# A change to a kernel

A Trainium2 kernel in Tile for eight cores. Each change is traced through the code before it is run; then its result is given, and at the end why.

## The inputs

From the reference program:

~~~python
kernel_name = 'mk_early_fusion_d1_tok_img1024_r4_0d92e9'
~~~

The reference program's inputs, by name, type and shape, before any split over the cores:

~~~text
x: bfloat16 [32, 3, 96, 96]
txt: bfloat16 [32, 77, 256]
L0_tok_ln1_g: bfloat16 [768]
L0_tok_ln1_b: bfloat16 [768]
L0_tok_W_proj: bfloat16 [768, 256]
L0_tok_b_proj: bfloat16 [256]
L0_tok_ln2_g: bfloat16 [256]
L0_tok_ln2_b: bfloat16 [256]
L0_tok_cls_token: bfloat16 [1, 1, 256]
L0_tok_pos_emb: bfloat16 [1, 37, 256]
L0_attn_Wq: bfloat16 [256, 256]
L0_attn_Wk: bfloat16 [256, 256]
L0_attn_Wv: bfloat16 [256, 256]
L0_attn_Wf1: bfloat16 [256, 32]
L0_attn_Wf2: bfloat16 [32, 256]
L0_attn_Wbeta: bfloat16 [256, 8]
L0_attn_Wog1: bfloat16 [256, 32]
L0_attn_Wog2: bfloat16 [32, 256]
L0_attn_norm_w: bfloat16 [256]
L0_attn_Wo: bfloat16 [256, 256]
L0_ffn_phi_w: bfloat16 [2048, 256]
L0_ffn_phi_b: bfloat16 [2048]
L0_ffn_expert_w: bfloat16 [64, 256, 256]
L0_ffn_expert_b: bfloat16 [64, 256]
~~~

## The kernel

This version passes the check below.

~~~python
import numpy as np
import ml_dtypes
import concourse.bass as bass
from concourse import mybir
from concourse.kernels.custom_comms.mesh import (
    tile_mesh_allgather_device,
    tile_mesh_alltoall_device,
)
BF = mybir.dt.bfloat16
F32 = mybir.dt.float32
U16 = mybir.dt.uint16
A = mybir.AluOpType
AF = mybir.ActivationFunctionType
GROUPS = [list(range(8))]
NT = 114
DBG = None
def input_shard_spec():
    ax = ("core_a", "core_b", "hbm")
    return {
        "x": (ax, None, None, None),
        "txt": (ax, None, None),
        "L0_ffn_expert_w": (ax, None, None),
        "L0_ffn_expert_b": (ax, None),
    }
def host_consts():
    p = np.arange(128)
    ident = np.eye(128)
    blk = (p[:, None] // 32 == p[None, :] // 32).astype(np.float64)
    blkm = blk / 32.0
    indp = (p[:, None] % 32 == p[None, :] % 32).astype(np.float64)
    indn = (p[:, None] // 32 == np.arange(4)[None, :]).astype(np.float64)
    id32 = (p[:, None] % 32 == np.arange(32)[None, :]).astype(np.float64)
    ones = np.ones((128, 128))
    perm = np.zeros((128, 128))
    for row in range(NT):
        tok = row + 1 if row < 36 else (0 if row == 36 else row)
        perm[row, tok] = 1.0
    cb = np.concatenate([ident, blk, blkm, indp, indn, id32, ones, perm], axis=1)
    s = (p % 16)[:, None]
    t = (np.arange(32) % 16)[None, :]
    lt = s < t
    same = [(s >> k) == (t >> k) for k in range(5)]
    ma = lt & same[1]
    mb = lt & same[2] & ~same[1]
    mc = lt & same[3] & ~same[2]
    md = lt & ~same[3]
    mq = (s <= np.arange(16)[None, :])
    cm = np.concatenate([ma, mb, mc, md, mq], axis=1).astype(np.uint16) * 0xFFFF
    cu = np.zeros((NT, 143))
    for tok in range(NT):
        c, t_ = divmod(tok, 16)
        if t_ <= 7:
            cu[tok, c * 17:c * 17 + 17] -= 1.0
            if c >= 1:
                cu[tok, 136 + c - 1] -= 1.0
        elif c < 7:
            cu[tok, 136 + c] -= 1.0
        cu[tok, c * 17 + 1 + t_:c * 17 + 17] += 1.0
    return cb.astype(ml_dtypes.bfloat16), cm.astype(np.uint16), cu.astype(np.float32)
def kernel(tc, ins, outs):
    nc = tc.nc
    pin = [True]
    class Ordered:
        def __init__(self, eng):
            self.eng = eng
        def __getattr__(self, name):
            f = getattr(self.eng, name)
            def call(*a, **k):
                ins = f(*a, **k)
                if pin[0]:
                    tc.keep_in_program_order(ins)
                return ins
            return call
    V, S, P, T = Ordered(nc.vector), Ordered(nc.scalar), Ordered(nc.gpsimd), Ordered(nc.tensor)
    out = outs[0][:, :, :]
    ins = {k: v[(slice(None),) * len(v.shape)] for k, v in ins.items()}
    cb_np, cm_np, cu_np = host_consts()
    cb_d = nc.inline_tensor(cb_np, name="cst_bf")
    cm_d = nc.inline_tensor(cm_np, name="cst_mask")
    cu_d = nc.inline_tensor(cu_np, name="cst_cum")
    def mm(o, l, r, start=True, stop=True):
        return T.matmul(o, l, r, start=start, stop=stop)
    tab = [None]
    def chain(ins):
        if tab[0] is not None:
            tc.add_manual_dep(ins.ins, tab[0].ins.name,
                              mybir.DependencyInfo(mybir.DependencyClass.NoSync, mybir.DependencyReason.DATA),
                              reason="table order")
        tab[0] = ins
        return ins
    def act(o, i, f, **k):
        ins = S.activation(o, i, f, **k)
        return ins if f in (AF.Copy, AF.Square) else chain(ins)
    def table(name):
        chain(S.preload_act_table_set(name))
    def tt(eng, o, a, b, op):
        return eng.tensor_tensor(o, a, b, op)
    TAGS = {"xsq": "bd11", "zt": "lm01", "zc": "rt", "zn": "uw00", "xnp": "re", "xr": "bd10", "gw": "bd00", "wpj": "bd01", "phn": "rtb1", "tcx": "lm10", "hp": "lm00", "pos": "tn001", "ad2": "tn011", "g2": "tn101", "adp": "tn111", "lnk0": "ltq00", "lnk1": "ltq10", "rk0": "tn002", "rk1": "tn012",
            "vc0": "uw10", "vc1": "uw11", "fm": "fm", "gm": "fm", "wk": "tn002", "wq": "tn012", "wv": "tn102", "wo": "tn112",
            "sp": "lm11", "csb": "x00", "txn": "uw01"}
    for h_ in "01":
        for n_, t_ in (("sqk", "sq"), ("pr", "sq"), ("bt", "bt"), ("t2", "bt")):
            TAGS[n_ + h_] = t_ + h_
        for n_ in ("lw0", "kn", "kb", "rt", "re"):
            TAGS[n_ + h_] = n_
        for b_ in "01":
            u_ = h_ + b_
            for n_, t_ in (("lny", "x"), ("bst", "x"), ("x", "x"), ("bs", "z"), ("sa", "uw"), ("z", "lm"), ("mt", "t2_"), ("y", "tn"), ("ysq", "u2"), ("ry", "ltq"), ("un", "u2")):
                for l_ in ("", "1", "2"):
                    TAGS[n_ + u_ + l_] = t_ + u_ + ("1" if t_ == "tn" else "")
    PERSIST = {"cb", "h0", "h1", "phT", "phbf", "eps5"}
    with tc.sbuf_pool(name="w", bufs=1) as wp, tc.psum_pool(name="ps", bufs=7) as pp, tc.psum_pool(name="pw", bufs=1) as pw:
      cur_pool = [None]
      def sb(shape, dt, name):
          pool = wp if name in PERSIST else cur_pool[0]
          return pool.tile(shape, dt, name=name, tag=TAGS.get(name, name))
      ap_cm = tc.sbuf_pool(name="a", bufs=1)
      cur_pool[0] = ap_cm.__enter__()
      if True:
        def bank(dt=F32, n=512):
            return pp.tile([128, n], dt, name="bank", tag="bank")
        table("natural_log_exp_and_others")
        warm_ps = pw.tile([128, 512], F32, name="warm")
        wz = wp.tile([128, 512], BF, name="wz")
        V.memset(wz[:], 0.0)
        def warm(n):
            for _ in range(n):
                mm(warm_ps[:], wz[:, 0:128], wz[:])
        xin = ins["x"]
        xr = sb([112, 2304], BF, "xr")
        wpj = sb([48, 16, 256], BF, "wpj")
        g1 = sb([48, 16], BF, "g1")
        b1 = sb([48, 16], BF, "b1")
        wsrc = ins["L0_tok_W_proj"].rearrange("(p q c) e -> c p q e", p=16, c=3)
        gsrc = ins["L0_tok_ln1_g"].rearrange("(p q c) -> c p q", p=16, c=3)
        bsrc = ins["L0_tok_ln1_b"].rearrange("(p q c) -> c p q", p=16, c=3)
        def ldx(eng, b, c):
            dst = xr[c * 16:c * 16 + 16, b * 576:b * 576 + 576].rearrange("p (h w) -> p h w", h=6)
            eng.dma_start(out=dst, in_=xin[b, c].rearrange("(h p) w -> p h w", p=16))
        gw = sb([112, 8, 260], BF, "gw")
        V.memset(xr[32:64, :], 0.0)
        with nc.allow_non_contiguous_dma("small strided gains"):
            for c in range(3):
                P.dma_start(out=g1[c * 16:c * 16 + 16], in_=gsrc[c])
            for c in range(3):
                nc.sync.dma_start(out=wpj[c * 16:c * 16 + 16], in_=wsrc[c])
            for k in range(9):
                ldx(nc.sync, k // 3, k % 3)
            for c in range(3):
                P.dma_start(out=b1[c * 16:c * 16 + 16], in_=bsrc[c])
            for k in range(9, 12):
                ldx(P, k // 3, k % 3)
        cb = sb([128, cb_np.shape[1]], BF, "cb")
        cm = sb([128, cm_np.shape[1]], U16, "cm")
        cu = sb([NT, 143], F32, "cu")
        nc.sync.dma_start(out=cb[:], in_=cb_d[:, :])
        ident = cb[:, 0:128]
        blk = cb[:, 128:256]
        blkm = cb[:, 256:384]
        indp = cb[:, 384:512]
        indn = cb[:, 512:516]
        id32 = cb[:, 516:548]
        ones = cb[:, 548:676]
        h0 = sb([128, 4, 256], BF, "h0")
        tcx = sb([78, 4, 256], BF, "tcx")
        nc.sync.dma_start(out=tcx[1:78], in_=ins["txt"].rearrange("b t d -> t b d"))
        def ldw(eng, name, key):
            t = sb([128, 2, ins[key].shape[1]], BF, name)
            eng.dma_start(out=t[:], in_=ins[key].rearrange("(k p) e -> p k e", p=128))
            return t
        pos = sb([72, 256], BF, "pos")
        pos0 = sb([1, 256], BF, "pos0")
        cls = sb([1, 256], BF, "cls")
        ad2 = sb([72, 256], BF, "ad2")
        g2 = sb([72, 256], BF, "g2")
        bpj = sb([1, 256], BF, "bpj")
        nc.sync.dma_start(out=bpj[:], in_=ins["L0_tok_b_proj"].unsqueeze(0))
        nc.sync.dma_start(out=pos0[:], in_=ins["L0_tok_pos_emb"][0, 0:1])
        nc.sync.dma_start(out=cls[:], in_=ins["L0_tok_cls_token"][0])
        P.dma_start(out=g2[:], in_=ins["L0_tok_ln2_g"].unsqueeze(0).to_broadcast([72, 256]))
        P.dma_start(out=pos[0:36], in_=ins["L0_tok_pos_emb"][0, 1:37])
        P.dma_start(out=pos[36:72], in_=ins["L0_tok_pos_emb"][0, 1:37])
        P.dma_start(out=ad2[:], in_=ins["L0_tok_ln2_b"].unsqueeze(0).to_broadcast([72, 256]))
        phn = sb([128, 16, 256], BF, "phn")
        nc.sync.dma_start(out=phn[:], in_=ins["L0_ffn_phi_w"].rearrange("(s p) d -> p s d", p=128))
        wf1 = ldw(nc.sync, "wf1", "L0_attn_Wf1")
        wf2 = sb([32, 256], BF, "wf2")
        wo2 = sb([32, 256], BF, "wo2")
        nc.sync.dma_start(out=wf2[:], in_=ins["L0_attn_Wf2"][:, :])
        wk = ldw(nc.sync, "wk", "L0_attn_Wk")
        wbt = ldw(nc.sync, "wbt", "L0_attn_Wbeta")
        nc.sync.dma_start(out=cu[:], in_=cu_d[:, :])
        wq = ldw(nc.sync, "wq", "L0_attn_Wq")
        nc.sync.dma_start(out=cm[:], in_=cm_d[:, :])
        wv = ldw(nc.sync, "wv", "L0_attn_Wv")
        wo1 = ldw(nc.sync, "wo1", "L0_attn_Wog1")
        nc.sync.dma_start(out=wo2[:], in_=ins["L0_attn_Wog2"][:, :])
        wo = ldw(nc.sync, "wo", "L0_attn_Wo")
        nw = sb([128, 2], BF, "nw")
        phb = sb([128, 16], BF, "phb")
        with nc.allow_non_contiguous_dma("small"):
            nc.sync.dma_start(out=nw[:], in_=ins["L0_attn_norm_w"].rearrange("(k p) -> p k", p=128))
            nc.sync.dma_start(out=phb[:], in_=ins["L0_ffn_phi_b"].rearrange("(s p) -> p s", p=128))
        on48 = sb([112, 1], F32, "on48")
        V.memset(on48[:], 1.0)
        eps5 = sb([128, 1], F32, "eps5")
        V.memset(eps5[:], 1e-5)
        epsk = sb([128, 1], F32, "epsk")
        V.memset(epsk[:], 1e-6)
        epsy = sb([128, 1], F32, "epsy")
        V.memset(epsy[:], 4e-6)
        sel = sb([2, 2, 72], BF, "sel")
        xT = sb([128, 2, 512], BF, "xT")
        RTB = [sb([128, 32, 128], BF, f"rtb{hh}") for hh in range(2)]
        V.memset(gw[32:64], 0.0)
        V.memset(gw[:, :, 256:260], 1.0)
        V.memset(xT[:], 0.0)
        g1f = sb([48, 16], F32, "g1f")
        gb = sb([48, 16, 2], BF, "gb")
        V.tensor_copy(g1f[:], g1[:])
        V.tensor_copy(gb[:, :, 1], g1[:])
        def rstd_of(var_ap, n, parts, name):
            l_ = sb([128, n], F32, name + "l")
            r = sb([128, n], F32, name)
            act(l_[0:parts, :], var_ap, AF.Ln, bias=eps5[0:parts])
            act(r[0:parts, :], l_[0:parts, :], AF.Exp, scale=-0.5)
            return r
        def normalise(src, dst, n, groups, name):
            stt_ = sb([128, groups, 6], F32, name + "st")
            mv = sb([128, groups, 2], F32, name + "mv")
            for b in range(groups):
                V.bn_stats(stt_[0:n, b, :], src[0:n, b, :])
            for b in range(groups):
                V.bn_aggr(mv[0:n, b, :], stt_[0:n, b, :])
            rs = rstd_of(mv[0:n, :, 1], groups, n, name + "rs")
            yield
            for b in range(groups):
                V.tensor_scalar(dst[0:n, b, :], src[0:n, b, :], mv[0:n, b, 0:1], rs[0:n, b:b + 1], A.subtract, A.mult)
        warm(9)
        order = [0, 8, 1, 9, 2, 10, 3, 11, 4, 12, 5, 13, 6, 14, 7, 15]
        for n_, q in enumerate(order):
            o = gw[(q // 8) * 64:(q // 8) * 64 + 48, q % 8, 0:256]
            if n_ % 3 < 2:
                V.tensor_scalar(o, wpj[:, q, :], g1f[:, q:q + 1], None, A.mult)
            else:
                act(o, wpj[:, q, :], AF.Copy, scale=g1f[:, q:q + 1])
            if n_ == 7:
                V.tensor_copy(gb[:, :, 0], b1[:])
        row_ps = bank()
        for q in range(16):
            mm(row_ps[0:2, 0:256], gb[:, q, :], wpj[:, q, :], start=(q == 0), stop=False)
        xsq = sb([112, 144, 8], BF, "xsq")
        xs1 = sb([112, 144], F32, "xs1")
        xq3 = xr[:].rearrange("p (t q) -> p t q", q=16)
        for b in range(4):
            bsl = slice(b * 576, b * 576 + 568)
            V.tensor_copy(xr[64:112, bsl], xr[0:48, b * 576 + 8:b * 576 + 576])
        zps = [bank(), bank()]
        for gp in range(2):
            for q in range(8):
                mm(zps[gp][0:72, 0:257], xr[:, gp * 1152 + q:gp * 1152 + 1152:16], gw[:, q, 0:257], start=(q == 0), stop=(q == 7))
        for gp in range(2):
            tsl = slice(gp * 72, gp * 72 + 72)
            tt(V, xsq[:, tsl], xq3[:, tsl, 0:8], xq3[:, tsl, 0:8], A.mult)
            V.tensor_reduce(xs1[:, tsl], xsq[:, tsl], mybir.AxisListType.X, A.add)
            if gp == 0:
                V.tensor_copy(sel[0:2, 0, :], cb[0:2, 0:1].to_broadcast([2, 72]))
                V.tensor_copy(sel[0:2, 1, :], cb[0:2, 1:2].to_broadcast([2, 72]))
        mm(row_ps[0:2, 0:256], cb[0:1, 0:2], bpj[:], start=False, stop=True)
        row = sb([2, 256], BF, "row")
        S.copy(row[:], row_ps[0:2, 0:256])
        csw = bank()
        for k in range(2):
            mm(csw[0:72, k * 256:k * 256 + 256], sel[:, k, :], row[:])
        csb = sb([72, 512], F32, "csb")
        S.copy(csb[:], csw[0:72, :])
        bw, cs = csb[:, 0:256], csb[:, 256:512]
        for gp in range(2):
            mm(zps[gp][0:72, 257:258], xs1[:, gp * 72:gp * 72 + 72], on48[:])
        tt(V, tcx[0:1], cls[:].unsqueeze(1).to_broadcast([1, 4, 256]), pos0[:].unsqueeze(1).to_broadcast([1, 4, 256]), A.add)
        txn = sb([78, 4, 256], BF, "txn")
        lnt = normalise(tcx, txn, 78, 4, "lnt")
        next(lnt)
        phT = sb([128, 2, 2048], BF, "phT")
        def phi_piece(k):
            kk, s8 = k // 2, k % 2
            tp = bank(BF, 1024)
            for s in range(8):
                T.transpose(tp[:, s * 128:s * 128 + 128], phn[:, s8 * 8 + s, kk * 128:kk * 128 + 128], ident)
            S.copy(phT[:, kk, s8 * 1024:s8 * 1024 + 1024], tp[:])
        P.memset(RTB[0][:], 0.0)
        vc = [sb([128, 32, 32], BF, f"vc{hh}") for hh in range(2)]
        for hh in range(2):
            P.memset(vc[hh][:], 0.0)
        hp = sb([72, 2, 256], BF, "hp")
        adp = sb([72, 256], BF, "adp")
        tt(P, adp[:], pos[:], ad2[:], A.add)
        wbe = sb([128, 2, 8, 32], BF, "wbe")
        for kk in range(2):
            P.tensor_copy(wbe[:, kk], wbt[:, kk, :].unsqueeze(2).to_broadcast([128, 8, 32]))
        nwf = sb([128, 2], F32, "nwf")
        P.tensor_copy(nwf[:], nw[:])
        phbf = sb([128, 16], F32, "phbf")
        P.tensor_copy(phbf[:], phb[:])
        wos = sb([128, 2, 256], BF, "wos")
        for hh in range(2):
            P.tensor_scalar(wos[:, hh, :], wo[:, hh, :], nwf[:, hh:hh + 1], None, A.mult)
        BD = {}
        for hh in range(2):
            for bp in range(2):
                bd_ = sb([128, 3, 16, 128], BF, f"bd{hh}{bp}")
                BD[(hh, bp)] = [bd_[:, k] for k in range(3)]
                if hh == 0:
                    for k in range(3):
                        P.memset(bd_[:, k], 0.0)
        zt = sb([72, 2, 256], F32, "zt")
        zc = sb([72, 2, 256], F32, "zc")
        zn = sb([72, 2, 256], BF, "zn")
        xnp = sb([72, 2, 256], BF, "xnp")
        mu1 = sb([72, 2, 2], F32, "mu1")
        nmu = sb([72, 2], F32, "nmu")
        var1 = sb([72, 2], F32, "var1")
        for gp in range(2):
            V.tensor_scalar(mu1[:, gp, :], zps[gp][0:72, 256:258], 1.0 / 768.0, None, A.mult)
        tt(V, var1[:], mu1[:, :, 0], mu1[:, :, 0], A.mult)
        tt(V, var1[:], mu1[:, :, 1], var1[:], A.subtract)
        rs1 = rstd_of(var1[:], 2, 72, "rs1")
        V.tensor_scalar(nmu[:], mu1[:, :, 0], -1.0, None, A.mult)
        for gp in range(2):
            V.scalar_tensor_tensor(zc[:, gp, :], cs, nmu[:, gp:gp + 1], zps[gp][0:72, 0:256], A.mult, A.add)
        list(lnt)
        for gp in range(2):
            V.scalar_tensor_tensor(zt[:, gp, :], zc[:, gp, :], rs1[0:72, gp:gp + 1], bw, A.mult, A.add)
        for kk in range(2):
            tp = bank(BF, 1024)
            for b in range(4):
                T.transpose(tp[:, b * 128:b * 128 + 78], txn[0:78, b, kk * 128:kk * 128 + 128], ident[0:78, 0:78])
            src = tp[:, 0:512].rearrange("p (b t) -> p b t", t=128)
            dst = xT[:, kk, :].rearrange("p (b t) -> p b t", t=128)
            (S.copy if kk else V.tensor_copy)(dst[:, :, 37:NT], src[:, :, 1:78])
            V.tensor_copy(dst[:, :, 0:1], src[:, :, 0:1])
        phi_piece(0)
        list(normalise(zt, zn, 72, 2, "ln0"))
        phi_piece(1)
        phi_piece(2)
        phi_piece(3)
        tt(V, zn[:], zn[:], g2[:].unsqueeze(1).to_broadcast([72, 2, 256]), A.mult)
        tt(V, hp[:], zn[:], adp[:].unsqueeze(1).to_broadcast([72, 2, 256]), A.add)
        list(normalise(hp, xnp, 72, 2, "lnp"))
        warm(4)
        for kk in range(2):
            tp = bank(BF, 1024)
            for gp in range(2):
                T.transpose(tp[:, gp * 72:gp * 72 + 72], xnp[0:72, gp, kk * 128:kk * 128 + 128], ident[0:72, 0:72])
            src = tp[:, 0:144].rearrange("p (b t) -> p b t", t=36)
            dst = xT[:, kk, :].rearrange("p (b t) -> p b t", t=128)[:, :, 1:37]
            S.copy(dst, src)
        pin[0] = False
        for b in range(4):
            nc.sync.dma_start(out=h0[0:36, b, :], in_=hp[(b % 2) * 36:(b % 2) * 36 + 36, b // 2, :])
        nc.sync.dma_start(out=h0[36:NT], in_=tcx[:])
        table("softplus")
        def lowrank_mid(w1, name):
            a = bank()
            for kk in range(2):
                mm(a[0:32, :], w1[:, kk, :], xT[:, kk, :], start=(kk == 0), stop=(kk == 1))
            m = sb([32, 512], BF, name)
            V.tensor_copy(m[:], a[0:32, :])
            return m
        def clear(bp, k):
            tc.keep_in_program_order(nc.vector.memset(BD[(1, bp)][k], 0.0))
        def proj(w, hh):
            r = bank()
            for kk in range(2):
                mm(r[:], w[:, kk, hh * 128:hh * 128 + 128], xT[:, kk, :], start=(kk == 0), stop=(kk == 1))
            return r
        fm = lowrank_mid(wf1, "fm")
        for k in range(3):
            clear(0, k)
        kps = [proj(wk, hh) for hh in range(2)]
        sp = sb([NT, 4, 256], F32, "sp")
        for bp in range(2):
            fz = bank()
            for i in range(2):
                b = bp * 2 + i
                mm(fz[0:NT, i * 256:i * 256 + 256], fm[:, b * 128:b * 128 + NT], wf2[:])
            act(sp[:, bp * 2:bp * 2 + 2, :].rearrange("p b e -> p (b e)"), fz[0:NT, :], AF.Softplus, scale=-1.0)
        table("silu_and_others")
        KS, Q2, BT, G2 = [None] * 2, [None] * 2, [None] * 2, [None] * 2
        SS = [None, None]
        bps, qps = [], []
        for hh in range(2):
            b_ = bank()
            for kk in range(2):
                mm(b_[:], wbe[:, kk, hh * 4:hh * 4 + 4, :], xT[:, kk, :], start=(kk == 0), stop=(kk == 1))
            bps.append(b_)
            ks = sb([128, 512], BF, f"ks{hh}")
            act(ks[:], kps[hh][:], AF.Silu)
            KS[hh] = ks
            sq = sb([128, 512], BF, f"sqk{hh}")
            tc.keep_in_program_order(tt(V, sq[:], ks[:], ks[:], A.mult))
            if hh == 0:
                clear(1, 0)
            else:
                clear(1, 1)
                clear(1, 2)
            bt = sb([128, 512], BF, f"bt{hh}")
            act(bt[:], bps[hh][:], AF.Tanh, scale=0.5)
            BT[hh] = bt
            qp = proj(wq, hh)
            q2 = sb([128, 32, 16], BF, f"q2{hh}")
            act(q2[:].rearrange("p c t -> p (c t)"), qp[:], AF.Silu)
            Q2[hh] = q2
            ss = bank()
            mm(ss[:], blk, sq[:])
            SS[hh] = ss
        table("natural_log_exp_and_others")
        def late_proj():
            table("silu_and_others")
            for hh in range(2):
                vp = proj(wv, hh)
                act(vc[hh][:, :, 16:32], vp[:].rearrange("p (c t) -> p c t", t=16), AF.Silu)
            gm = lowrank_mid(wo1, "gm")
            for hh in range(2):
                gz = bank()
                mm(gz[:], wo2[:, hh * 128:hh * 128 + 128], gm[:])
                g = sb([128, 512], BF, f"gt{hh}")
                act(g[:], gz[:], AF.Tanh, scale=0.5)
                G2[hh] = g
            table("natural_log_exp_and_others")
        BL, RT, VB, RQ, DI = {}, {}, {}, {}, {}
        def spread(dst, src, gsl, engs):
            for j in range(4):
                q = slice(32 * j, 32 * j + 32)
                o, i_ = gsl(dst[q, :, 32 * j:32 * j + 32]), gsl(src[q])
                e = engs[j]
                if e is S:
                    S.copy(o, i_)
                else:
                    e.tensor_copy(o, i_)
        def front(hh):
            el = sb([128, 32, 17], BF, f"el{hh}")
            er = sb([128, 32, 17], BF, f"er{hh}")
            dc = sb([128, 4, 7], BF, f"dc{hh}")
            ces = []
            for bp in range(2):
                ce = bank()
                for i in range(2):
                    mm(ce[:, i * 143:i * 143 + 143], sp[:, bp * 2 + i, hh * 128:hh * 128 + 128], cu[:])
                ces.append(ce[:, 0:286].rearrange("p (i c) -> p i c", i=2))
            lnk = sb([128, 512], F32, f"lnk{hh}")
            act(lnk[:], SS[hh][:], AF.Ln, bias=epsk[:])
            rk = sb([128, 512], BF, f"rk{hh}")
            act(rk[:], lnk[:], AF.Exp, scale=-0.5)
            for bp in range(2):
                eo = slice(bp * 16, bp * 16 + 16)
                act(el[:, eo, :].rearrange("p (i c) t -> p i (c t)", i=2), ces[bp][:, :, 0:136], AF.Exp, scale=-1.0)
                act(er[:, eo, :].rearrange("p (i c) t -> p i (c t)", i=2), ces[bp][:, :, 0:136], AF.Exp)
                act(dc[:, bp * 2:bp * 2 + 2, :], ces[bp][:, :, 136:143], AF.Exp)
            yield
            kn = sb([128, 32, 16], BF, f"kn{hh}")
            knf = kn[:].rearrange("p c t -> p (c t)")
            tt(V, knf, KS[hh][:], rk[:], A.mult)
            kb = sb([128, 32, 16], BF, f"kb{hh}")
            V.scalar_tensor_tensor(kb[:].rearrange("p c t -> p (c t)"), BT[hh][:], 1.0, knf, A.add, A.mult)
            yield
            V.tensor_scalar(er[:], er[:], 3e34, None, A.min)
            V.tensor_scalar(el[:], el[:], 3e34, None, A.min)
            bl = sb([128, 32, 48], BF, f"bl{hh}")
            rt = sb([128, 32, 32], BF, f"rt{hh}")
            rtb = RTB[hh]
            lw0 = sb([128, 32, 16], BF, f"lw0{hh}")
            tt(V, rt[:, :, 0:16], kn[:], er[:, :, 0:16], A.mult)
            tt(V, lw0[:], kb[:], el[:, :, 1:17], A.mult)
            pr = sb([128, 32, 16], BF, f"pr{hh}")
            tt(V, pr[:], lw0[:], rt[:, :, 0:16], A.mult)
            cps = bank()
            mm(cps[:], blk, pr[:].rearrange("p c t -> p (c t)"))
            tt(V, rt[:, :, 16:32], kn[:], er[:, :, 1:17], A.mult)
            RT[hh], BL[hh] = rt, bl
            spread(rtb, rt, lambda a: a, [V, S, V, S] if hh == 0 else [P] * 4)
            yield
            tt(V, bl[:, :, 0:16], kb[:], el[:, :, 0:16], A.mult)
            tt(P, bl[:, :, 32:48], Q2[hh][:], el[:, :, 1:17], A.mult)
            t2 = sb([128, 32, 16], BF, f"t2{hh}")
            tt(V, t2[:], cps[:].rearrange("p (c t) -> p c t", t=16), bl[:, :, 0:16], A.mult)
            tt(V, bl[:, :, 16:32], lw0[:], t2[:], A.subtract)
            yield
            re = sb([128, 4, 8, 32], BF, f"re{hh}")
            P.memset(re[:, :, 7, :], 0.0)
            tt(P, re[:, :, 0:7, :], rt[:].rearrange("p (b c) t -> p b c t", c=8)[:, :, 0:7, :],
               dc[:].unsqueeze(3).to_broadcast([128, 4, 7, 32]), A.mult)
            di = sb([128, 4, 7, 32], BF, f"di{hh}")
            for b in range(4):
                tt(P, di[:, b], id32.unsqueeze(1).to_broadcast([128, 7, 32]),
                   dc[:, b, :].unsqueeze(2).to_broadcast([128, 7, 32]), A.mult)
            DI[hh] = di
            if hh == 0:
                P.memset(RTB[1][:], 0.0)
            vb = sb([128, 32, 64], BF, f"vb{hh}")
            rq = sb([128, 32, 48], BF, f"rq{hh}")
            VB[hh], RQ[hh] = vb, rq
            V.transpose(vb[:, :, 0:32], vc[hh][:])
            yield
            V.transpose(vb[:, :, 32:64], bl[:, :, 0:32])
            yield
            V.transpose(rq[:, :, 0:32], re[:].rearrange("p b c t -> p (b c) t"))
        GN = [i * 8 + c for i in range(2) for c in range(7)]
        QS = [slice(32 * j, 32 * j + 32) for j in range(4)]
        YN = [sb([128, 4, NT], BF, f"yn{hh}") for hh in range(2)]
        def v7(ap):
            return ap.rearrange("p (i c) t -> p i c t", c=8)[:, :, 0:7, :]
        def g32(ps):
            return ps[:].rearrange("p (g t) -> p g t", t=32)
        def unit(hh, bp):
            g0 = bp * 16
            u = f"{hh}{bp}"
            B1, B2, B3 = BD[(hh, bp)]
            ltq = sb([128, 16, 48], BF, "ltq" + u)
            for i in range(2):
                ps = bank()
                for c in range(8):
                    g = i * 8 + c
                    mm(ps[:, c * 48:c * 48 + 48], RTB[hh][:, g0 + g, :], BL[hh][:, g0 + g, :])
                S.copy(ltq[:, i * 8:i * 8 + 8, :], ps[:, 0:384].rearrange("p (c t) -> p c t", t=48))
            ltu = ltq[:].bitcast(U16)
            lm = sb([128, 4, 16, 32], BF, "lm" + u)
            def msk(l):
                tt(V, lm[:, l].bitcast(U16), ltu[:, :, 0:32],
                   cm[:, 32 * l:32 * l + 32].unsqueeze(1).to_broadcast([128, 16, 32]), A.bitwise_and)
                return lm[:, l]
            yield
            la = msk(0)
            u2 = sb([128, 16, 32], BF, "u2" + u)
            tt(V, u2[:], id32.unsqueeze(1).to_broadcast([128, 16, 32]), la, A.subtract)
            lb = msk(1)
            t2_ = sb([128, 16, 32], BF, "t2_" + u)
            V.transpose(t2_[:], u2[:])
            spread(B1, lb, v7, [V] * 4)
            spread(B3, u2[:], lambda a: a, [V, V, V, S])
            lc = msk(2)
            spread(B2, lc, v7, [P] * 4)
            ld = msk(3)
            tcur = t2_
            for l, bl_ in ((1, B1), (2, B2)):
                ps = bank()
                for g in GN:
                    mm(ps[:, g * 32:g * 32 + 32], bl_[:, g, :], tcur[:, g, :])
                x = sb([128, 16, 32], BF, f"x{u}{l}")
                act(v7(x[:]), v7(g32(ps)), AF.Copy, scale=-1.0)
                yield
                if l == 1:
                    spread(B1, ld, v7, [P] * 4)
                ps2 = bank()
                mm(v7(g32(ps2)), ident, v7(tcur[:]), start=True, stop=False)
                for g in GN:
                    mm(ps2[:, g * 32:g * 32 + 32], B3[:, g, :], x[:, g, :], start=False, stop=(g == GN[-1]))
                tn = sb([128, 16, 32], BF, f"tn{u}{l}")
                S.copy(v7(tn[:]), v7(g32(ps2)))
                un = sb([128, 16, 32], BF, f"un{u}{l}")
                for i in range(2):
                    V.transpose(un[:, i * 8:i * 8 + 7, :], tn[:, i * 8:i * 8 + 7, :])
                spread(B3, un[:], v7, [V, S, V, S])
                tcur = tn
                yield
            uw = sb([128, 16, 64], BF, "uw" + u)
            z = sb([128, 16, 64], BF, "z" + u)
            for i in range(2):
                ps = bank()
                for c in range(8):
                    g = i * 8 + c
                    mm(ps[:, c * 64:c * 64 + 64], B3[:, g, :], VB[hh][:, g0 + g, :])
                S.copy(uw[:, i * 8:i * 8 + 8, :], ps[:].rearrange("p (c t) -> p c t", t=64))
            yield
            for i in range(2):
                ps = bank()
                for c in range(7):
                    g = i * 8 + c
                    mm(ps[:, c * 64:c * 64 + 64], B1[:, g, :], uw[:, g, :])
                S.copy(z[:, i * 8:i * 8 + 7, :], ps[:, 0:448].rearrange("p (c t) -> p c t", t=64))
            yield
            for i in range(2):
                ps = bank()
                for c in range(7):
                    g = i * 8 + c
                    mm(ps[:, c * 64:c * 64 + 64], B3[:, g, :], z[:, g, :])
                o = uw[:, i * 8:i * 8 + 7, :]
                tt(V, o, o, ps[:, 0:448].rearrange("p (c t) -> p c t", t=64), A.subtract)
            spread(B3, uw[:, :, 32:64], lambda a: a, [V, S, V, S])
            spread(B2, uw[:, :, 0:32], lambda a: a, [V, P, V, P])
            tt(V, RQ[hh][:, g0:g0 + 16, 32:48].bitcast(U16), ltu[:, :, 32:48],
               cm[:, 128:144].unsqueeze(1).to_broadcast([128, 16, 16]), A.bitwise_and)
            yield
            mt = sb([128, 16, 32], BF, "mt" + u)
            xq = sb([128, 16, 16], BF, "xq" + u)
            for i in range(2):
                ps = bank()
                for c in range(1, 8):
                    g = i * 8 + c
                    mm(ps[:, c * 48:c * 48 + 48], B3[:, g, :], RQ[hh][:, g0 + g, :])
                pv = ps[:, 0:384].rearrange("p (c t) -> p c t", t=48)
                tt(V, mt[:, i * 8 + 1:i * 8 + 7, :], DI[hh][:, bp * 2 + i, 1:7, :], pv[:, 1:7, 0:32], A.subtract)
                tt(V, xq[:, i * 8 + 1:i * 8 + 8, :], BL[hh][:, g0 + i * 8 + 1:g0 + i * 8 + 8, 32:48], pv[:, 1:8, 32:48], A.subtract)
            def cut(lo, hi):
                return lambda ap: ap.rearrange("p (i c) t -> p i c t", c=8)[:, :, lo:hi, :]
            spread(B1, mt, cut(1, 7), [V, P, V, P])
            bst = sb([128, 16, 32], BF, "bst" + u)
            bs = sb([128, 16, 32], BF, "bs" + u)
            ps = bank()
            for g in GN:
                mm(ps[:, g * 32:g * 32 + 32], B2[:, g, :], RQ[hh][:, g0 + g, 0:32])
            S.copy(v7(bst[:]), v7(g32(ps)))
            for i in range(2):
                V.transpose(bs[:, i * 8:i * 8 + 7, :], bst[:, i * 8:i * 8 + 7, :])
            op = bank()
            for g in range(16):
                mm(op[:, g * 16:g * 16 + 16], B2[:, g, :], RQ[hh][:, g0 + g, 32:48], start=(g == 0), stop=False)
            yield
            sall = sb([128, 2, 8, 32], BF, "sa" + u)
            bsv = bs[:].rearrange("p (i c) t -> p i c t", c=8)
            P.tensor_copy(sall[:, :, 1, :], bsv[:, :, 0, :])
            sp_ = sall[:].rearrange("p i c t -> p (i c) t")
            for c in range(2, 8):
                ps = bank()
                for i in range(2):
                    prev = bsv[:, i, 0, :] if c == 2 else sall[:, i, c - 1, :]
                    mm(ps[:, i * 32:i * 32 + 32], B1[:, i * 8 + c - 1, :], prev)
                tt(V, sall[:, :, c, :], ps[:, 0:64].rearrange("p (i t) -> p i t", t=32), bsv[:, :, c - 1, :], A.add)
                if c == 4:
                    spread(B3, sp_, cut(1, 5), [P, S, P, S])
                yield
            spread(B3, sp_, cut(5, 8), [V, S, V, S])
            for c in range(1, 8):
                for i in range(2):
                    g = i * 8 + c
                    mm(op[:, g * 16:g * 16 + 16], B3[:, g, :], xq[:, g, :], start=False, stop=(g == 15))
            y = sb([128, 256], BF, f"y{u}")
            V.scalar_tensor_tensor(y[:], G2[hh][:, bp * 256:bp * 256 + 256], 1.0, op[:, 0:256], A.add, A.mult)
            ysq = sb([128, 256], BF, f"ysq{u}")
            tt(V, ysq[:], y[:], y[:], A.mult)
            yield
            ys = bank()
            mm(ys[:, 0:256], blkm, ysq[:])
            lny = sb([128, 256], F32, f"lny{u}")
            act(lny[:], ys[:, 0:256], AF.Ln, bias=epsy[:])
            ry = sb([128, 256], BF, f"ry{u}")
            act(ry[:], lny[:], AF.Exp, scale=-0.5)
            y4 = y[:].rearrange("p (b t) -> p b t", t=128)
            r4 = ry[:].rearrange("p (b t) -> p b t", t=128)
            yo = YN[hh][:, bp * 2:bp * 2 + 2, :]
            tt(V, yo[:, :, 0:36], y4[:, :, 1:37], r4[:, :, 1:37], A.mult)
            tt(V, yo[:, :, 36:37], y4[:, :, 0:1], r4[:, :, 0:1], A.mult)
            tt(V, yo[:, :, 37:NT], y4[:, :, 37:NT], r4[:, :, 37:NT], A.mult)
        def step(*gens):
            live = False
            for g_ in gens:
                if next(g_, 0) is None:
                    live = True
            return live
        f0, f1 = front(0), front(1)
        ua, ub, uc_, ud = unit(0, 0), unit(0, 1), unit(1, 0), unit(1, 1)
        step(f0)
        step(f1)
        step(f0)
        step(f0)
        step(f0)
        step(ua, ub)
        late_proj()
        step(f0)
        step(ua, ub)
        step(f0)
        step(f1)
        step(ua, ub)
        step(f0)
        step(f1)
        step(ua, ub)
        step(f1)
        step(ua, ub)
        step(uc_, ud)
        while step(ua, ub, f1, uc_, ud):
            pass
        h1 = sb([128, 4, 256], F32, "h1")
        for b in range(4):
            ps = bank()
            for hh in range(2):
                mm(ps[0:NT, 0:256], YN[hh][:, b, :], wos[:, hh, :], start=(hh == 0), stop=(hh == 1))
            tt(V, h1[0:NT, b, :], ps[0:NT, 0:256], h0[0:NT, b, :], A.add)
        if DBG:
            DBG(nc, "h1", h1[:])
        ap_cm.__exit__(None, None, None)
        fp_cm = tc.sbuf_pool(name="f", bufs=1, reuse_waits="tile")
        cur_pool[0] = fp_cm.__enter__()
        ew = sb([128, 8, 2, 256], BF, "ew")
        nc.sync.dma_start(out=ew[:], in_=ins["L0_ffn_expert_w"].rearrange("n (k p) h -> p n k h", p=128))
        eb = sb([1, 8, 256], BF, "eb")
        nc.sync.dma_start(out=eb[:], in_=ins["L0_ffn_expert_b"].unsqueeze(0))
        x2 = sb([128, 4, 256], BF, "x2")
        list(normalise(h1, x2, NT, 4, "ln2"))
        x2T = sb([128, 2, 4, NT], BF, "x2T")
        for kk in range(2):
            tp = bank(BF, 1024)
            for b in range(4):
                T.transpose(tp[:, b * 128:b * 128 + NT], x2[0:NT, b, kk * 128:kk * 128 + 128], ident[0:NT, 0:NT])
            src = tp[:, 0:512].rearrange("p (b t) -> p b t", t=128)[:, :, 0:NT]
            if kk == 0:
                V.tensor_copy(x2T[:, kk], src)
            else:
                S.copy(x2T[:, kk], src)
        ET = sb([128, 16, 4, NT], BF, "ET")
        XS = [sb([128, 8, 256], BF, f"XS{z}") for z in range(2)]
        XR = [sb([128, 8, 256], BF, f"XR{z}") for z in range(2)]
        order = [list(range(0, 16, 2)), list(range(1, 16, 2))]
        seq = order[0] + order[1]
        def logits(s):
            ps = bank()
            for kk in range(2):
                mm(ps[:, 0:456], phT[:, kk, s * 128:s * 128 + 128], x2T[:, kk].rearrange("p b t -> p (b t)"), start=(kk == 0), stop=(kk == 1))
            act(ET[:, s].rearrange("p b t -> p (b t)"), ps[:, 0:456], AF.Exp, bias=phbf[:, s:s + 1])
            return ps
        def dispatch(s, ps):
            for b in range(4):
                mm(ps[0:NT, 456 + b * 4:456 + b * 4 + 4], ET[:, s, b, :], indn)
            tps = bank(BF, 1024)
            for b in range(4):
                T.transpose(tps[0:NT, b * 128:b * 128 + 128], ET[:, s, b, :], ident)
            rd = sb([128, 16], F32, f"rd{s % 3}")
            V.reciprocal(rd[0:NT], ps[0:NT, 456:472])
            dt_ = sb([128, 512], BF, f"dt{s % 3}")
            tt(V, dt_[0:NT].rearrange("p (n k) -> p n k", k=32), tps[0:NT, 0:512].rearrange("p (n k) -> p n k", k=32),
               rd[0:NT].unsqueeze(2).to_broadcast([NT, 16, 32]), A.mult)
            return dt_
        def pool_x(s, dt_):
            px = bank()
            for b in range(4):
                mm(px[:, 0:256], dt_[0:NT, b * 128:b * 128 + 128], x2[0:NT, b, :], start=(b == 0), stop=(b == 3))
            S.copy(XS[s % 2][:, s // 2, :], px[:, 0:256])
        pend = []
        lg = logits(seq[0])
        for k, s in enumerate(seq):
            nx = logits(seq[k + 1]) if k < 15 else None
            pend.append((s, dispatch(s, lg)))
            lg = nx
            if len(pend) == 2:
                pool_x(*pend.pop(0))
            if k == 8:
                tile_mesh_alltoall_device(tc, XR[0][:], XS[0][:], replica_groups=GROUPS)
        pool_x(*pend.pop(0))
        tile_mesh_alltoall_device(tc, XR[1][:], XS[1][:], replica_groups=GROUPS)
        sC = bank()
        for s in range(16):
            mm(sC[:, 0:456], indp, ET[:, s].rearrange("p b t -> p (b t)"), start=(s == 0), stop=(s == 15))
        lnC = sb([128, 456], F32, "lnC")
        act(lnC[:], sC[:, 0:456], AF.Ln)
        rC = sb([128, 456], BF, "rC")
        act(rC[:], lnC[:], AF.Exp, scale=-1.0)
        for s in seq:
            ev = ET[:, s].rearrange("p b t -> p (b t)")
            tt(V, ev, ev, rC[:], A.mult)
        table("exp_and_others")
        YT = [sb([128, 256], BF, f"YT{z}") for z in range(2)]
        YG = [sb([128, 8, 256], BF, f"YG{z}") for z in range(2)]
        mhalf = sb([128, 1], F32, "mhalf")
        P.memset(mhalf[:], -0.5)
        def experts(z):
            xs_ps = bank()
            for r in range(8):
                mm(xs_ps[:, 0:256], ident, XR[z][:, r, :], start=(r == 0), stop=(r == 7))
            xc = sb([128, 256], F32, f"xc{z}")
            V.tensor_scalar(xc[:], xs_ps[:, 0:256], -33000.0, 65000.0, A.max, A.min)
            st3 = sb([128, 6], F32, f"st3{z}")
            mv3 = sb([128, 2], F32, f"mv3{z}")
            V.bn_stats(st3[:], xc[:])
            V.bn_aggr(mv3[:], st3[:])
            rs3 = sb([128, 1], F32, f"rs3{z}")
            P.tensor_scalar(rs3[:], mv3[:, 1:2], 1e-5, None, A.add)
            P.tensor_tensor(rs3[:], rs3[:], mhalf[:], A.pow)
            nb3 = sb([128, 1], F32, f"nb3{z}")
            V.scalar_tensor_tensor(nb3[:], mv3[:, 0:1], -1.0, rs3[:], A.mult, A.mult)
            xh = sb([128, 256], BF, f"xh{z}")
            act(xh[:], xc[:], AF.Tanh, scale=rs3[:], bias=nb3[:])
            xhT = sb([128, 2, 128], BF, f"xhT{z}")
            tp = bank(BF, 1024)
            for kk in range(2):
                T.transpose(tp[:, kk * 128:kk * 128 + 128], xh[:, kk * 128:kk * 128 + 128], ident)
            V.tensor_copy(xhT[:].rearrange("p k t -> p (k t)"), tp[:, 0:256])
            ps = bank()
            for j in range(4):
                q = slice(32 * j, 32 * j + 32)
                n = z * 4 + j
                for kk in range(2):
                    mm(ps[q, 0:256], xhT[:, kk, 32 * j:32 * j + 32], ew[:, n, kk, :], start=(kk == 0), stop=False)
                mm(ps[q, 0:256], ones[0:1, 0:32], eb[0:1, n, :], start=False, stop=True)
            V.tensor_copy(YT[z][:], ps[:, 0:256])
            tile_mesh_allgather_device(tc, YG[z][:], YT[z][:], "R p f -> S p R f", replica_groups=GROUPS)
        experts(0)
        experts(1)
        OS = sb([128, 4, 256], BF, "OS")
        V.memset(OS[:], 0.0)
        yb = [bank() for _ in range(4)]
        for z in range(2):
            for b in range(4):
                for s8 in range(8):
                    mm(yb[b][0:NT, 0:256], ET[:, s8 * 2 + z, b, :], YG[z][:, s8, :], start=(z == 0 and s8 == 0), stop=(z == 1 and s8 == 7))
                if z == 1:
                    tt(V, OS[0:NT, b, :], yb[b][0:NT, 0:256], h1[0:NT, b, :], A.add)
        OG = sb([128, 8, 1024], BF, "OG")
        tile_mesh_allgather_device(tc, OG[:], OS[:].rearrange("p b d -> p (b d)"), "R p f -> S p R f", replica_groups=GROUPS)
        og = OG[:].rearrange("p r (b d) -> p (r b) d", d=256)
        od = out.rearrange("n t d -> t n d")
        nc.scalar.dma_start(out=od[1:37], in_=og[0:36])
        nc.scalar.dma_start(out=od[0:1], in_=og[36:37])
        nc.sync.dma_start(out=od[37:76], in_=og[37:76])
        nc.sync.dma_start(out=od[76:NT], in_=og[76:NT])
        fp_cm.__exit__(None, None, None)
~~~

## The check

Each version is built for the chip and then run in the instruction-level simulator with its race detector on. The run must end, and the outputs must be finite and agree with the reference within bounds. A version can fail by a data race, a semaphore race, a deadlock, NaN or inf, wrong values, a read of memory that it has not written, or a refusal by the build. The simulator fills memory that was never written with NaN and refuses most reads of bytes that still belong to an earlier tile. Tile gives a tile its slot at its first write; tiles of one tag take their slots in the order in which the code first writes them, while other ready work may be reordered; a deadlock over slots is found when the kernel is built. The race detector takes semaphore waits and drains, with what follows from them, as order. Queue order serves between TensorE's matmuls and transposes, except in the row-tile case below; on another engine it does not order a compute instruction's write after an earlier compute instruction's read, whatever the distance. It also counts as data races, when nothing orders them, two engines on one PSUM bank and 32-partition quadrant, reads included; two matmuls from different row tiles of one tiling mode into one bank and quadrant; and two Pool instructions in which different Q7 cores both read or both write the same 16 partitions, the cores being counted from each operand's start partition. A wait on an engine's compute instruction covers its earlier compute instructions. Most reads of SBUF or PSUM bytes last written under another tensor's name are refused, padding included.

## Change 1, to the kernel above

~~~diff
--- before.py
+++ after.py
@@ -670,13 +670,12 @@
         step(ua, ub)
         step(f0)
         step(f1)
-        step(ua, ub)
-        step(f0)
         step(f1)
-        step(ua, ub)
         step(f1)
+        step(uc_, ud)
         step(ua, ub)
         step(uc_, ud)
+        step(ua, ub)
         while step(ua, ub, f1, uc_, ud):
             pass
         h1 = sb([128, 4, 256], F32, "h1")
~~~

### Trace

1. The diff has one hunk, in the hand-written schedule after `late_proj()`.
   - It removes `step(ua, ub)` and `step(f0)` between two `step(f1)` lines.
   - It removes another `step(ua, ub)` before the last `step(f1)`.
   - It adds `step(uc_, ud)` ahead of the remaining `step(ua, ub)`, and a `step(ua, ub)` after the existing `step(uc_, ud)`.
   - No shape, tag or index expression changes. Touched indirectly: the stages of `front(0)`, `front(1)` and the four units, with tags `kn`, `kb`, `rt`, `lw0`, `re`, `rq0`, `lm10`, `lm11`, `ltq1x` and the bank pool of 7.

2. New order of stages:
   - f0 1, f1 1, f0 2, 3, 4, (ua, ub) 1, `late_proj`, f0 5, (ua, ub) 2, f0 6;
   - f1 2, 3, 4, (uc_, ud) 1, (ua, ub) 3, (uc_, ud) 2, (ua, ub) 4;
   - then the loop `while step(ua, ub, f1, uc_, ud)`.

3. Do the moved f1 stages still have their inputs? f1 2 first writes `kn1` and `kb1`. Their predecessors `kn0` and `kb0` are last read in f0 3 and f0 4, both traced earlier. `lw01` follows `lw00`, last read in f0 4. `rt1` follows `rt0`, last read by the Pool multiply into `re` in f0 5. `spread(rtb, ...)` for hh=1 follows `P.memset(RTB[1][:], 0.0)`, also in f0 5. Every slot therefore has its last reader written before its next first writer, so these tags form no cycle.

4. Is (uc_, ud) 1 too early? It multiplies `RTB[hh][:, g0 + g, :]` by `BL[hh][:, g0 + g, :]` with hh=1. `BL[1]` is set in f1 3. Its columns 0:16, 16:32 and 32:48 are written in f1 4 by `tt(V, bl[:, :, 0:16], ...)`, the subtract and the Pool multiply. f1 4 directly precedes it. `ltq10` reuses `lnk1`'s slot, whose last reader is the `rk` activation of f1 1. That closes.

5. (uc_, ud) 2 writes `lm10` and `lm11`. These replace `tcx`, read by the h0 DMA and earlier work, and `sp`, last read by the `ce` matmuls of f1 1. `BD[(1, bp)]` was cleared by `clear`. Banks: `cps` of f1 3 is consumed in f1 4 with no unit stage between, and a unit holds only `op` across yields, much later. Nothing fails here.

6. Later hh=1 reads: loop trip 1 runs f1 5 (sets `VB[1]`, `RQ[1]`), trip 2 f1 6, trip 3 f1 7. uc_ 3 runs on trip 1, so uc_ 6, the first reader of `VB[1]`, runs on trip 4. Within a trip f1 also precedes uc_. hh=1 is complete.

7. Is `front(0)` complete? It has six yields, so seven stages. Stage 5 ends after `V.transpose(vb[:, :, 0:32], vc[hh][:])`, stage 6 after `V.transpose(vb[:, :, 32:64], bl[:, :, 0:32])`. Stage 7 is `V.transpose(rq[:, :, 0:32], re[:].rearrange(...))`. Each `next` runs one stage. The count of `step(f0)` lines is now 1 + 3 + 1 + 1 = 6, against 7 before. The loop names `f1` but not `f0`. Stage 7 for hh=0 never executes, so that instruction is not emitted.

8. Does another line write `rq0[:, :, 0:32]`? The only other writer is in the unit: `tt(V, RQ[hh][:, g0:g0 + 16, 32:48].bitcast(U16), ...)`, which covers only columns 32:48. `rq0` has no entry in `TAGS`, so it has its own tag, and no memset covers it. Columns 0:32 of all 32 groups stay unwritten.

9. Are they read? Unit stage 9 for hh=0 issues `mm(ps[:, c * 48:c * 48 + 48], B3[:, g, :], RQ[hh][:, g0 + g, :])`, 48 columns, of which 32 are unwritten; the first is g=1. The same stage issues `mm(ps[:, g * 32:g * 32 + 32], B2[:, g, :], RQ[hh][:, g0 + g, 0:32])`. The results feed `mt`, `bst`, the state and `h1`. Partial initialisation through 32:48 gives the tile its slot, so no slot wait hangs on the missing write.

10. Weighing: the reordering itself closes in steps 3 to 6, but the lost seventh stage of `front(0)` is certain on every schedule. The forecast is a read of never-written `rq0` columns at unit stage 9 for hh=0. NaN would be the consequence, ranked second to the read itself.

Verdict before the run: it reads memory that it has not written, or goes out of bounds (chance of passing: 2 in 100).

### Result

The version read memory that it had not written, or went out of bounds.

~~~text
concourse.bass_interp.WorkerFailure: Worker process crashed during simulation: 1 (exit code 1), 2 (exit code 1), 3 (exit code 1), 4 (exit code 1), 5 (exit code 1), 6 (exit code 1), 7 (exit code 1), 8 (exit code 1)
Worker 1 raised RuntimeError: Attempt to read data for sbuf tensor rq0_654 (id: 123) accessed memory that's partially uninitialized
(The other workers' errors are in this exception's `raised`, and on stderr.)
~~~

## Trying a fix

Steps 7 to 9 found this: the message's `rq0_654` is the hh=0 `rq` tile, partially uninitialized because the removed `step(f0)` was the seventh. One call must return after f0 6; here it goes before f1 5, whose `re1` takes the `re` slot that stage 7 still reads.

~~~diff
--- before.py
+++ after.py
@@ -671,4 +671,5 @@
         step(f0)
         step(f1)
+        step(f0)
         step(f1)
         step(f1)
~~~

The seventh `step(f0)` writes columns 0:32 of `rq0` before unit stage 9, and reads `re0` before f1 5 writes `re1`. No tile or byte of space is added. The remaining risk is the closer spacing of the units: four `op` banks can be live together, which leaves three of seven for banks used within a stage, as in the original. The early hh=1 stages had their inputs in the trace, so a pass is likely. Chance of passing: 88 in 100.

The patched version passed the check.

The run confirms that the seventh `step(f0)` cures the fault: the missing write is now emitted. The patched version was not run on a chip. The patch adds no further ordering and gives up only the removal of that one call; the earlier `step(uc_, ud)` stays. Naming `f0` before `f1` in the closing `while` line would also serve by the code. Four live `op` banks did not block the build.

## Why change 1 failed

The rule comes from the code: `step` calls `next` once per generator, so a generator runs at most as many stages as it gets calls, and one that the closing loop leaves out gets no others. Before the change, seven written calls matched the seven stages of `front(0)`.

By the code, a chip would be harmed too (not run): the matmuls would take whatever bytes lay in those columns into `mt`, `bst` and `h1`.

The trace in hindsight. The forecast was right. Step 7 decided it, and steps 8 and 9 carried the missing write to its readers; all three recount correctly. The failing run left the closures of steps 3 to 6 open beyond the build, because it stopped at the read. The patched version passed with the moved hh=1 stages in place, so in that order no slot, bank or race fault showed up in the check.

To carry over. When a hand-written schedule of generator steps is edited, count the yields that each generator executes (a `yield` inside a loop counts once per pass) plus one against its step calls, and check whether the draining loop includes that generator; if it does not, a missing call silently drops its last stage.
